# A change to a kernel

A Trainium2 kernel in raw Bass. Each change is traced through the code before it is run; then its result is given, and at the end why.

## The inputs

From the reference program:

~~~python
kernel_name = 'mk_adj_preln_d2_adj_512_1dd73d'
~~~

The reference program's inputs, by name, type and shape:

~~~text
x: float32 [128, 128, 512]
adj: float32 [128, 128, 128]
L0_gnn_W: float32 [8, 512, 64]
L0_gnn_b: float32 [8, 64]
L0_gnn_a_self: float32 [8, 64]
L0_gnn_a_neigh: float32 [8, 64]
L1_gnn_W1: float32 [1024, 512]
L1_gnn_b1: float32 [1024]
L1_gnn_gamma: float32 [1024]
L1_gnn_beta: float32 [1024]
L1_gnn_W2: float32 [512, 1024]
L1_gnn_b2: float32 [512]
~~~

## The kernel

This version passes the check below. Parts that the changes do not touch are left out, as marked.

~~~python
import concourse.bass as bass
from concourse import mybir
from contextlib import ExitStack
F32 = mybir.dt.float32
F32R = mybir.dt.float32r
ALU = mybir.AluOpType
ACT = mybir.ActivationFunctionType
X = mybir.AxisListType.X
P = 128
AHEAD = 5
UNROLL = 4
EPS = 1e-5
SLOPE = 0.2
ABSENT = -float(2 ** 36)
TINY = 1e-30
class Graph:
    def __init__(self, base, loop=None):
        self.base, self.loop = base, loop
    def plus(self, n):
        return Graph(self.base + n, self.loop)
    def within(self, total):
        return self.loop is not None or 0 <= self.base < total
    def slot(self, ring):
        return self.base % ring
    def has(self, back):
        return self.loop is not None or self.base >= back
    def count(self, back=0, per=1):
        n = (self.base + 1 - back) * per
        return n if self.loop is None else self.loop * (UNROLL * per) + n
    def uses(self, ring, per):
        n = (self.base // ring + 1) * per
        return n if self.loop is None else self.loop * (UNROLL // ring * per) + n
def turns(eng, turn, total, before={}):
    loops = (total - AHEAD - 3) // UNROLL
    for t in range(-AHEAD, 2):
        if t in before:
            before[t]()
        turn(Graph(t))
    with eng.Fori(0, loops) as k:
        for u in range(2, UNROLL + 2):
            turn(Graph(u, k))
    for t in range(2 + loops * UNROLL, total + 2):
        turn(Graph(t))
def gnn_two_layers(nc, x, xT, adj2, W0T, W0U, b0, a_diag, W1T, b1, gammaT, betaT, W2T, b2, out):
    NG, N, D = x.shape
    HEADS = b0.shape[0]
    UN = D // HEADS
    DH = W1T.shape[1]
    DC, HC = D // P, DH // P
    HALF = 512
    HH = HEADS // 2
    CB = HC // 2
    UE = UN + 1
    D2 = D // 2
    EW = 2 * HEADS
    SELF = HEADS + 2
    ROWS = HEADS + 1
    ctx = ExitStack()
    with ctx:
        def sb(name, shape, dt=F32):
            return ctx.enter_context(nc.sbuf_tensor(name, shape, dt))
        def sem(name):
            return ctx.enter_context(nc.semaphore(name))
# ... lines 64 to 66 left out
        raw = sb("raw", [P, 4, 4 * HALF])
        ident = sb("ident", [P, P])
# ... lines 69 to 75 left out
        b2_bc = sb("b2_bc", [P, D])
        t_bc = sb("t_bc", [P, D])
        gamma_beta = sb("gamma_beta", [P, 2, HC])
        x_in = sb("x_in", [P, 4, D])
        adj_in = sb("adj_in", [P, 4, 2, N])
        inc = sb("inc", [P, 2, 2, N])
        mask = sb("mask", [P, N])
# ... lines 83 to 86 left out
        G = sb("G", [P, 4, N + 2])
        G_hi, G_lo = sb("G_hi", [P, N], F32R), sb("G_lo", [P, N], F32R)
        st0 = sb("st0", [P, 6])
# ... lines 90 to 92 left out
        dev = raw[:, 3, DH:2 * DH]
# ... lines 94 to 97 left out
        xT_in = sb("xT_in", [P, 2, DC, N])
        xc = sb("xc", [P, DC, N])
        h0 = sb("h0", [P, DC, 2, N], F32R)
        feats = sb("feats", [P, 2, HEADS, UE])
        e_blk = sb("e_blk", [P, 32])
        mv0 = e_blk[:, HEADS:SELF]
        eT = sb("eT", [P, 32])
# ... lines 105 to 108 left out
        att = sb("att", [P, HEADS, N])
        att_low = sb("att_low", [P, HEADS, N])
        neg_max = sb("neg_max", [P, HEADS])
        attT = sb("attT", [P, HEADS, N])
        rden = sb("rden", [P, HEADS])
        x1 = sb("x1", [P, 2, D])
# ... lines 115 to 124 left out
        def bank(name, n=1):
            return ctx.enter_context(nc.psum_tensor(name, [P, n * HALF], F32))
        p_w1a = bank("p_w1a")
        p_w1b = bank("p_w1b")
        p_att = bank("p_att", 2)
# ... lines 130 to 133 left out
        o_sc = p_ta[:, :]
        p_G = p_tb[:, 0:N + 1]
        p_o = p_att[:, :].rearrange("p (b c) -> p b c", b=2)[:, :, 0:HH * UE].rearrange("p b (h u) -> p b h u", u=UE)
        s_in = [sem(f"s_in{i}") for i in range(4)]
        s_xT = [sem(f"s_xT{i}") for i in range(2)]
        s_out = [sem(f"s_out{i}") for i in range(2)]
        s_vectors, s_small = sem("s_vectors"), sem("s_small")
        s_raw = [sem(f"s_raw{i}") for i in range(5)]
# ... lines 142 to 144 left out
        k_hi, k_lo0, k_lo1, k_lo2 = sem("k_hi"), sem("k_lo0"), sem("k_lo1"), sem("k_lo2")
        k_sums, k_sums_sb, k_mean, k_mean_sb, k_cent = sem("k_sums"), sem("k_sums_sb"), sem("k_mean"), sem("k_mean_sb"), sem("k_cent")
        s_stats0, s_mv0, s_ve0, s_rs0, s_xc = (sem("s_" + n) for n in ("stats0", "mv0", "ve0", "rs0", "xc"))
        s_h0_hi, s_h0_lo, s_feats, s_feats_sb = (sem("s_" + n) for n in ("h0_hi", "h0_lo", "feats", "feats_sb"))
        s_e_blk, s_es_low, s_eT, s_en_out, s_en_bc, s_u = (sem("s_" + n) for n in ("e_blk", "es_low", "eT", "en_out", "en_bc", "u"))
        s_mask, s_max, s_neg_s, s_neg_m, s_shifts, s_att = (sem("s_" + n) for n in ("mask", "max", "neg_s", "neg_m", "shifts", "att"))
        s_exp, s_attT, s_attT_sb, s_o, s_rden, s_osc, s_x1 = (sem("s_" + n) for n in ("exp", "attT", "attT_sb", "o", "rden", "osc", "x1"))
        s_inc, s_sizes, s_row, s_cnt1, s_inv0, s_inv, s_beT, s_G, s_G_sb = (sem("s_" + n) for n in ("inc", "sizes", "row", "cnt1", "inv0", "inv", "beT", "G", "G_sb"))
        s_stats1, s_mv1, s_ve1, s_rs1, s_nm1, s_G_rs, s_h, s_hs, s_xh, s_rest = (sem("s_" + n) for n in ("stats1", "mv1", "ve1", "rs1", "nm1", "G_rs", "h", "hs", "xh", "rest"))
        s_hg, s_hg_hi, s_hg_lo, s_w1, s_pre, s_r = (sem("s_" + n) for n in ("hg", "hg_hi", "hg_lo", "w1", "pre", "r"))
        s_nm2a, s_nm2, s_sq2, s_ve2, s_rs2, s_rB, s_rB_out, s_rT, s_rT_hi, s_rT_lo = (sem("s_" + n) for n in ("nm2a", "nm2", "sq2", "ve2", "rs2", "rB", "rB_out", "rT", "rT_hi", "rT_lo"))
        s_w2, s_z, s_z_hi, s_z_lo, s_y, s_y_sb = (sem("s_" + n) for n in ("w2", "z", "z_hi", "z_lo", "y", "y_sb"))
        s_G_hi, s_G_lo = sem("s_G_hi"), sem("s_G_lo")
        en_rows = nc.dram_tensor("en_rows", [ROWS, N], F32, kind="Internal").ap()
        r_blocks = nc.dram_tensor("r_blocks", [P, DH], F32, kind="Internal").ap()
        block = ctx.enter_context(nc.Block())
        W0v, W1v, W2v = (w.rearrange("(c p) n -> p c n", p=P) for w in (W0T, W1T, W2T))
        PIECES = [
            (W0v, W0_hi[:, :, :, 0:D2], W0_lo[:, :, :, 0:D2]),
# ... lines 164 to 168 left out
        def piece(n):
            return raw[:, n % 4, :].rearrange("p (c n) -> p c n", c=4)
        def as_laid(n):
            return piece(n) if n else raw[:, 0, :].rearrange("p (c b n) -> p c b n", c=4, b=2)
        SMALL = 5
# ... lines 174 to 178 left out
        def _(sp):
            def nth(g):
                return g.base if g.loop is None else g.loop * UNROLL + g.base
            def load_x(g):
                sp.dma_start(x_in[:, g.slot(4), :], x[bass.ds(nth(g), 1), :, :].rearrange("a p d -> p (a d)")).then_inc(s_in[g.slot(4)], 16)
            def load_adj(g):
                if g.has(4):
                    sp.wait_ge(s_inc, g.count(4))
                    sp.wait_ge(s_mask, g.count(4))
                    sp.wait_ge(s_row, g.count(4))
                sp.dma_start(adj_in[:, g.slot(4), :, :], adj2[bass.ds(nth(g), 1), :, :, :].rearrange("a p t n -> p (a t) n")).then_inc(s_in[g.slot(4)], 16)
            def load(g):
                load_x(g)
                load_adj(g)
            def load_xT(g):
                if g.has(2):
                    sp.wait_ge(s_xc, g.count(2))
                sp.dma_start(xT_in[:, g.slot(2), :, :],
                             xT[bass.ds(nth(g), 1), :, :, :].rearrange("a p c n -> p (a c) n")).then_inc(s_xT[g.slot(2)], 16)
            def load_last_piece():
                sp.wait_ge(k_hi, 1)
                sp.wait_ge(k_lo0, 1)
                sp.dma_start(piece(4), PIECES[4][0]).then_inc(s_raw[4], 16)
            def bc(v, n):
                return v.rearrange("(a n) -> a n", a=1).broadcast_to([P, n])
            load(Graph(0))
            load_xT(Graph(0))
            sp.dma_start(a_sb[:, :, :, :], a_diag).then_inc(s_vectors, 16)
            load(Graph(1))
            def turn(t):
                g = t.plus(4)
                if g.within(NG) and (g.loop is not None or g.base >= 2):
                    load_xT(g)
                if t.plus(5).within(NG) and (t.loop is not None or t.base >= -1):
                    load_adj(t.plus(5))
                if g.within(NG + 2):
                    sp.wait_ge(s_eT, g.count())
                    for q in range(4):
                        sp.dma_start(en_rows[:, 32 * q:32 * (q + 1)], eT[32 * q:32 * q + ROWS, :]).then_inc(s_en_out, 16)
                    sp.wait_ge(s_en_out, g.count(per=64))
                    sp.dma_start(u[:, g.slot(2), :, :].rearrange("p h n -> p (h n)"),
                                 en_rows.rearrange("(a h) n -> a (h n)", a=1).broadcast_to([P, ROWS * N])).then_inc(s_en_bc, 16)
                g = t.plus(-2)
                if g.within(NG):
                    sp.wait_ge(s_y_sb, g.count())
                    sp.dma_start(out[bass.ds(nth(g), 1), :, :].rearrange("a p d -> p (a d)"), y[:, g.slot(2), :]).then_inc(s_out[g.slot(2)], 16)
                g = t
                if g.within(NG):
                    sp.wait_ge(s_rB, g.count())
                    sp.dma_start(r_blocks[:, :], rB).then_inc(s_rB_out, 16)
                    sp.wait_ge(s_rB_out, g.count(per=16))
                    for c in range(4):
                        sp.dma_start(rT[32 * c:32 * (c + 1), :].rearrange("a (k q b) -> a k q b", q=4, b=32),
                                     r_blocks.rearrange("(q a) (k c b) -> c a k q b", q=4, c=4, b=32)[c]).then_inc(s_rT, 16)
            def setup_rest():
                load_xT(Graph(1))
                sp.dma_start(b0_bc[:, :], bc(b0.rearrange("h u -> (h u)"), D)).then_inc(s_small, 16)
                sp.dma_start(gamma_beta[:, 0, :], gammaT).then_inc(s_small, 16)
                sp.dma_start(gamma_beta[:, 1, :], betaT).then_inc(s_small, 16)
                load(Graph(2))
                load(Graph(3))
                sp.dma_start(b1_bc[:, :], bc(b1, DH)).then_inc(s_small, 16)
                sp.dma_start(b2_bc[:, :], bc(b2, D)).then_inc(s_small, 16)
                load_last_piece()
            turns(sp, turn, NG, {-3: setup_rest})
            for i in range(2):
                sp.wait_ge(s_out[i], 16 * (NG // 2))
        @block.gpsimd
        def _(pool):
# ... lines 248 to 258 left out
            def rstd(g, mv, ve, rs, s_mv, s_ve, s_rs):
                pool.wait_ge(s_mv, g.count())
                nc.gpsimd.tensor_tensor(ve[:, :], mv[:, 1:2], eps[:, :], ALU.add).then_inc(s_ve, 1)
                pool.wait_ge(s_ve, g.count())
                nc.gpsimd.tensor_tensor(rs, ve[:, :], halfpow[:, :], ALU.pow).then_inc(s_rs, 1)
            def turn(t):
                g = t.plus(2)
                if g.within(NG):
                    pool.wait_ge(s_mask, g.count())
                    pool.wait_ge(s_en_bc, g.plus(2).count(per=16))
                    nc.gpsimd.tensor_tensor(u[:, g.slot(2), 0:HEADS, :], u[:, g.slot(2), 0:HEADS, :],
                                            mask[:, :].unsqueeze(1).broadcast_to([P, HEADS, N]), ALU.add).then_inc(s_u, 1)
                g = t.plus(4)
                if g.within(NG):
                    pool.wait_ge(s_xT[g.slot(2)], g.uses(2, 16))
                    pool.wait_ge(s_en_bc, g.count(per=16))
# ... lines 275 to 280 left out
                if g.within(NG):
                    if g.has(2):
                        pool.wait_ge(s_z, g.count(2))
                    pool.wait_ge(s_ve2, g.count())
                    nc.gpsimd.tensor_tensor(rs2[:, g.slot(2):g.slot(2) + 1], ve2[:, :], halfpow[:, :], ALU.pow).then_inc(s_rs2, 1)
                    s, s4 = g.slot(2), g.slot(4)
                    if g.plus(2).within(NG):
                        pool.wait_ge(s_shifts, g.plus(2).count())
                    pool.wait_ge(s_hs, g.count())
                    pool.wait_ge(s_x1, g.count())
                    nc.gpsimd.tensor_tensor(rest[s4], x1[:, s, :], rest[s4], ALU.add).then_inc(s_xh, 1)
# ... lines 292 to 316 left out
                                            ALU.subtract).then_inc(s_G_lo, 1)
                    pool.wait_ge(s_z_hi, g.count())
                    nc.gpsimd.tensor_tensor(z_lo[:, :], z[:, :], z_hi[:, :], ALU.subtract).then_inc(s_z_lo, 1)
                g = t.plus(5)
                if g.within(NG):
                    if g.has(1):
                        pool.wait_ge(s_rs0, g.count(1))
# ... lines 324 to 329 left out
        def _(act):
            def rounded(n):
                act.wait_ge(s_raw[n], 16)
                if n >= 3:
                    act.wait_ge(k_cent, n - 2)
                nc.scalar.activation(PIECES[n][1], as_laid(n), ACT.Copy).then_inc(k_hi, 1)
            def copy_sums():
                act.wait_ge(k_sums, 1)
                nc.scalar.activation(sums_sb[0:2, :], p_w1a[0:2, :], ACT.Copy).then_inc(k_sums_sb, 1)
            def copy_means():
                act.wait_ge(k_mean, 2)
                act.wait_ge(k_lo1, 2)
                nc.scalar.activation(mean_sb, p_w1a[:, :], ACT.Copy, scale=1.0 / DH).then_inc(k_mean_sb, 1)
                nc.scalar.activation(t_bc[:, :], p_tb[:, :], ACT.Copy).then_inc(k_mean_sb, 1)
# ... lines 344 to 350 left out
            def exps(g, half):
                act.wait_ge(s_shifts, g.count())
                if g.has(1):
                    act.wait_ge(s_attT, g.count(1))
                    act.wait_ge(s_att, g.count(1, per=2))
                for i in range(half * HH, (half + 1) * HH):
                    nc.scalar.activation(att[:, i, :], u[:, g.slot(2), i, :], ACT.Exp, bias=shifts[:, 0, i:i + 1])
                    last = nc.scalar.activation(att_low[:, i, :], u[:, g.slot(2), i, :], ACT.Exp, bias=shifts[:, 1, i:i + 1],
                                                scale=SLOPE)
                last.then_inc(s_exp, 1)
            def turn(t):
                if t.plus(1).within(NG):
                    exps(t.plus(1), 1)
                g = t.plus(3)
                if g.within(NG):
                    act.wait_ge(s_xc, g.count())
                    if g.has(1):
# ... lines 368 to 376 left out
                    if g.has(1):
                        act.wait_ge(s_nm2, g.count(1))
                    nc.scalar.activation(nm2a[:, :], sum2[:, 0:1], ACT.Copy, scale=-1.0 / DH).then_inc(s_nm2a, 1)
                g = t.plus(2)
                if g.within(NG):
                    act.wait_ge(s_in[g.slot(4)], g.uses(4, 32))
                    if g.has(1):
                        act.wait_ge(s_u, g.count(1))
                    nc.scalar.activation(mask[:, :], adj_in[:, g.slot(4), 0, :], ACT.Identity, bias=absent[:, :],
                                         scale=-ABSENT).then_inc(s_mask, 1)
                g = t
                if g.within(NG):
                    act.wait_ge(s_pre, g.count(per=2))
                    nc.scalar.activation(r[:, HALF:DH], r[:, HALF:DH], ACT.Relu, accum_out=sum2[:, 1:2]).then_inc(s_r, 1)
                g = t.plus(1)
                if g.within(NG):
                    act.wait_ge(s_attT, g.count())
                    if g.has(1):
                        act.wait_ge(s_o, g.count(1))
                    nc.scalar.activation(attT[:, :, :].rearrange("p h n -> p (h n)"), p_att[:, :],
                                         ACT.Copy).then_inc(s_attT_sb, 1)
                if t.base == -1:
                    copy_sums()
                if t.base == -1:
                    copy_means()
                g = t
                if g.within(NG):
# ... lines 404 to 410 left out
                    act.wait_ge(s_nm2, g.count())
                    if g.has(1):
                        act.wait_ge(s_ve2, g.count(1))
                    nc.scalar.activation(dev, r, ACT.Square, bias=nm2[:, :], accum_out=sq2[:, :]).then_inc(s_sq2, 1)
                g = t.plus(-1)
                if g.within(NG):
                    if g.has(1):
# ... lines 418 to 427 left out
                    act.wait_ge(s_rs1, g.count())
                    act.wait_ge(s_h, g.count())
                    nc.scalar.activation(rest[g.slot(4)], h[:, g.slot(2), :], ACT.Copy, scale=rs1[:, :]).then_inc(s_hs, 1)
                if t.plus(2).within(NG):
                    exps(t.plus(2), 0)
                g = t.plus(5)
                if g.within(NG) and (g.loop is not None or g.base >= 4):
                    act.wait_ge(s_x1, g.count(4))
                    n = g.base if g.loop is None else g.loop * UNROLL + g.base
                    act.dma_start(x_in[:, g.slot(4), :], x[bass.ds(n, 1), :, :].rearrange("a p d -> p (a d)")).then_inc(s_in[g.slot(4)], 16)
                g = t.plus(1)
                if g.within(NG):
                    act.wait_ge(s_nm1, g.count())
# ... lines 441 to 470 left out
            def setup_w1a():
                rounded(1)
            def setup_w1b():
                rounded(2)
            def setup_w2b():
                rounded(4)
            turns(act, turn, NG, {-2: setup_w1a, -1: setup_w1b, 0: setup_w2b})
        @block.vector
        def _(dve):
            nc.vector.memset(e_blk[:, :], 0.0).then_inc(k_e_pad, 1)
            dve.wait_ge(k_e_pad, 1)
            def rest_of(n, lo):
                dve.wait_ge(k_hi, n + 1)
                nc.vector.tensor_tensor(PIECES[n][2], as_laid(n), PIECES[n][1], ALU.subtract).then_inc(lo, 1)
            def setup_w0():
                rest_of(0, k_lo0)
                dve.wait_ge(k_wa, 1)
                nc.vector.tensor_copy(W0_hi[:, :, 0, D2:D2 + EW], wa_ps).then_inc(k_wa_hi, 1)
                dve.wait_ge(k_wa_hi, 1)
                nc.vector.tensor_tensor(W0_lo[:, :, 0, D2:D2 + EW], wa_ps, W0_hi[:, :, 0, D2:D2 + EW], ALU.subtract).then_inc(k_wa_lo, 1)
            def centre(m):
                for c in range(CB):
                    last = nc.vector.scalar_tensor_tensor(
                        piece(3 + m)[:, c, :], piece(3 + m)[:, c, :], gamma_beta[:, 0, m * CB + c:m * CB + c + 1],
                        mean_sb, ALU.mult, ALU.subtract)
                last.then_inc(k_cent, 1)
            def larger(g, half):
                dve.wait_ge(s_exp, g.count(per=2) - 1 + half)
                heads = slice(half * HH, (half + 1) * HH)
                nc.vector.tensor_tensor(att[:, heads, :], att[:, heads, :], att_low[:, heads, :], ALU.max).then_inc(s_att, 1)
            def feats_of(g, b, scale):
                nc.vector.scalar_tensor_tensor(feats[:, g.slot(2), b * HH:(b + 1) * HH, 0:UN],
                                               (p_fa, p_fb)[b][:, 0:D2].rearrange("p (h u) -> p h u", u=UN), scale,
                                               b0_bc[:, b * D2:(b + 1) * D2].rearrange("p (h u) -> p h u", u=UN),
                                               ALU.mult, ALU.add).then_inc(s_feats_sb, 1)
            def turn(t):
                g = t.plus(2)
                if g.within(NG):
                    dve.wait_ge(s_feats, g.count())
                    if g.base == 0:
# ... lines 511 to 518 left out
                                            ALU.mult).then_inc(s_e_blk, 1)
                    nc.vector.tensor_scalar(e_blk[:, SELF + HEADS:SELF + EW], p_fa[:, D2 + HEADS:D2 + EW], scale, SLOPE,
                                            ALU.mult, ALU.mult).then_inc(s_es_low, 1)
                    if g.has(2):
                        dve.wait_ge(s_o, g.count(2))
                    feats_of(g, 0, scale)
                m = t.plus(4)
                if m.within(NG + 2):
                    if g.within(NG):
                        dve.wait_ge(s_e_blk, g.count())
# ... lines 529 to 549 left out
                        dve.wait_ge(s_rB, g.count(1))
                    nc.vector.scalar_tensor_tensor(r[:, 0:HALF], p_w1a[:, :], inv[:, g.slot(4), 0:1],
                                                   b1_bc[:, 0:HALF], ALU.mult, ALU.add).then_inc(s_pre, 1)
                if t.plus(1).within(NG):
                    larger(t.plus(1), 1)
                g = t.plus(3)
                if g.within(NG):
                    dve.wait_ge(s_h0_hi, g.count())
                    nc.vector.scalar_tensor_tensor(h0[:, :, 1, :], xc[:, :, :], 0.0, h0[:, :, 0, :],
                                                   ALU.max, ALU.subtract).then_inc(s_h0_lo, 1)
                g = t.plus(2)
                if g.within(NG):
                    dve.wait_ge(s_in[g.slot(4)], g.uses(4, 32))
                    if g.has(2):
                        dve.wait_ge(s_G, g.count(2))
                        dve.wait_ge(s_beT, g.count(2))
# ... lines 566 to 605 left out
                    rest_of(1, k_lo1)
                g = t.plus(2)
                if g.within(NG):
                    dve.wait_ge(s_u, g.count())
                    nc.vector.reduce_max(neg_max[:, :], u[:, g.slot(2), 0:HEADS, :], X, negate=True).then_inc(s_max, 1)
                    dve.wait_ge(s_max, g.count())
                    nc.vector.tensor_tensor(neg_s[:, :], neg_max[:, :], e_blk[:, SELF:SELF + HEADS], ALU.subtract).then_inc(s_neg_s, 1)
# ... lines 613 to 630 left out
                if g.within(NG):
                    dve.wait_ge(s_osc, g.count())
                    if g.has(2):
                        dve.wait_ge(s_xh, g.count(2))
                    nc.vector.scalar_tensor_tensor(x1[:, s, :], o_sc, 0.0, x_in[:, g.slot(4), :],
                                                   ALU.max, ALU.add).then_inc(s_x1, 1)
                    dve.wait_ge(s_x1, g.count())
                    nc.vector.bn_stats(st1[:, :], x1[:, s, :]).then_inc(s_stats1, 1)
# ... lines 639 to 662 left out
                    dve.wait_ge(k_mean_sb, 2)
                    centre(0)
                    centre(1)
                if t.plus(2).within(NG):
                    larger(t.plus(2), 0)
                g = t.plus(-1)
                if g.within(NG):
                    dve.wait_ge(s_w2, g.count())
                    dve.wait_ge(s_rs2, g.count())
                    if g.has(1):
                        dve.wait_ge(s_z_lo, g.count(1))
                    nc.vector.scalar_tensor_tensor(z[:, :], p_w1a[:, :], rs2[:, g.slot(2):g.slot(2) + 1], t_bc[:, :],
                                                   ALU.mult, ALU.add).then_inc(s_z, 1)
                g = t.plus(5)
                if g.within(NG):
                    dve.wait_ge(s_in[g.slot(4)], g.uses(4, 32))
                    nc.vector.bn_stats(st0[:, :], x_in[:, g.slot(4), :]).then_inc(s_stats0, 1)
                    dve.wait_ge(s_stats0, g.count())
                    if g.has(1):
                        dve.wait_ge(s_ve0, g.count(1))
# ... lines 683 to 685 left out
                    nc.vector.tensor_tensor(hg_lo[:, :], p_w1b[:, :], hg_hi[:, :], ALU.subtract).then_inc(s_hg_lo, 1)
                if g.within(NG):
                    nc.vector.bn_aggr(mv0, st0[:, :]).then_inc(s_mv0, 1)
            turns(dve, turn, NG, {-3: setup_w0})
        @block.tensor
        def _(pe):
            mm = nc.tensor.matmul
# ... lines 693 to 700 left out
            def sums():
                pe.wait_ge(s_raw[3], 16)
                pe.wait_ge(s_raw[4], 16)
                pe.wait_ge(s_small, SMALL * 16)
                for c in range(HC):
                    last = mm(p_w1a[0:2, :], gamma_beta[:, :, c],
                              piece(3 + c // CB)[:, c % CB, :], start=c == 0, stop=c == HC - 1)
                last.then_inc(k_sums, 1)
            def spread():
                pe.wait_ge(k_sums_sb, 1)
                for row, dst in ((0, p_w1a), (1, p_tb)):
                    mm(dst[:, :], ident[0:2, row:row + 1].broadcast_to([2, P]), sums_sb[0:2, :],
                       start=True, stop=True).then_inc(k_mean, 1)
            def three(dst, hi, lo, w_hi, w_lo, first, final):
                mm(dst, hi, w_hi, start=first, stop=False)
                mm(dst, hi, w_lo, start=False, stop=False)
                return mm(dst, lo, w_hi, start=False, stop=final)
            def high(dst, hi, w_hi, w_lo, first):
                mm(dst, hi, w_hi, start=first, stop=False)
                mm(dst, hi, w_lo, start=False, stop=False)
            def low(dst, lo, w_hi, final):
                return mm(dst, lo, w_hi, start=False, stop=final)
            def part(c):
                return slice(c * P, (c + 1) * P)
            def hidden(g, half, dst):
                n = slice(half * HALF, (half + 1) * HALF)
                for c in range(DC):
                    high(dst[:, :], hg_hi[:, part(c)], W1_hi[:, c, n], W1_lo[:, c, n], c == 0)
                pe.wait_ge(s_hg_lo, g.count())
                for c in range(DC):
                    last = low(dst[:, :], hg_lo[:, part(c)], W1_hi[:, c, n], c == DC - 1)
                last.then_inc(s_w1, 1)
            def features(c, b):
                dst, n = ((p_fa, D2 + EW), (p_fb, D2))[b]
                return three(dst[:, 0:n], h0[:, c, 0, :], h0[:, c, 1, :], W0_hi[:, c, b, 0:n], W0_lo[:, c, b, 0:n], c == 0, c == DC - 1)
            def transposes(dst, src, s):
                for c in range(HALF // P):
                    last = nc.tensor.transpose(dst[:, c * P:(c + 1) * P], src[:, c * P:(c + 1) * P], ident[:, :])
                last.then_inc(s, 1)
            def turn(t):
# ... lines 741 to 752 left out
                        pe.wait_ge(s_G_sb, g.plus(3).count())
                    three(p_tb[:, :], G_hi[:, :], G_lo[:, :], z_hi[:, :], z_lo[:, :],
                          True, True).then_inc(s_y, 1)
                g = t.plus(1)
                if g.within(NG):
                    pe.wait_ge(s_att, g.count(per=2))
                    if g.has(1):
                        pe.wait_ge(s_osc, g.count(1))
                    for i in range(HEADS):
                        last = nc.tensor.transpose(p_att[:, i * N:(i + 1) * N], att[:, i, :], ident[:, :])
                    last.then_inc(s_attT, 1)
                g = t.plus(3)
                if g.within(NG):
                    pe.wait_ge(s_h0_lo, g.count())
                    if g.base == 0:
# ... lines 768 to 773 left out
                        features(c, 1)
                g = t.plus(1)
                if g.within(NG):
                    pe.wait_ge(s_attT_sb, g.count())
                    pe.wait_ge(s_feats_sb, g.count(per=2))
                    for i in range(HEADS):
                        last = mm(p_o[:, i // HH, i % HH, :], attT[:, i, :], feats[:, g.slot(2), i, :], start=True, stop=True)
                    last.then_inc(s_o, 1)
                if t.base == -1:
                    pe.wait_ge(s_G_sb, 1)
# ... lines 784 to 794 left out
                    for c in range(HC):
                        last = low(p_w1a[:, :], rT_lo[:, part(c)], W2_hi[:, c, :], c == HC - 1)
                    last.then_inc(s_w2, 1)
                g = t.plus(3)
                if g.within(NG):
                    features(2, 0)
                g = t.plus(1)
# ... lines 802 to 807 left out
                        last = mm(p_w1b[:, c * P:(c + 1) * P], h[:, g.slot(2), c * P:(c + 1) * P], G_rs[:, :],
                                  start=True, stop=True)
                    last.then_inc(s_hg, 1)
                g = t.plus(3)
                if g.within(NG):
                    features(2, 1)
                    features(3, 0)
# ... lines 815 to 826 left out
            def setup_w1():
                pe.wait_ge(k_lo1, 2)
                pe.wait_ge(k_mean_sb, 2)
            turns(pe, turn, NG, {-1: sums, 0: setup_w1})
_INS = ["x", "xT", "adj2", "W0T", "W0U", "b0", "a_diag", "W1T", "b1", "gammaT", "betaT", "W2T", "b2"]
def kernel(x, adj, L0_gnn_W, L0_gnn_b, L0_gnn_a_self, L0_gnn_a_neigh, L1_gnn_W1, L1_gnn_b1, L1_gnn_gamma,
# ... lines 833 to 855 left out
    for name in _INS:
        a = np.ascontiguousarray(laid[name])
        arrays[f"in_{name}"] = a
        args.append(nc.dram_tensor(f"in_{name}", a.shape, mybir.dt.from_np(a.dtype), kind="ExternalInput").ap())
    out = nc.dram_tensor("out", arrays["in_x"].shape, F32, kind="ExternalOutput").ap()
# ... lines 861 to 864 left out
~~~

## The check

Each version is built for the chip and then run in the instruction-level simulator with its race detector on. The run must end, and the outputs must be finite and agree with the reference within bounds. A version can fail by a data race, a semaphore race, a deadlock, NaN or inf, wrong values, a read of memory that it has not written, or a refusal by the build. The simulator fills memory that was never written with NaN and refuses most reads of bytes that still belong to an earlier tile.

## Change 1, to the kernel above

~~~diff
--- before.py
+++ after.py
@@ -7,7 +7,7 @@
 ACT = mybir.ActivationFunctionType
 X = mybir.AxisListType.X
 P = 128
-AHEAD = 5
+AHEAD = 6
 UNROLL = 4
 EPS = 1e-5
 SLOPE = 0.2
@@ -76,7 +76,8 @@
         b2_bc = sb("b2_bc", [P, D])
         t_bc = sb("t_bc", [P, D])
         gamma_beta = sb("gamma_beta", [P, 2, HC])
-        x_in = sb("x_in", [P, 4, D])
+        x_in = sb("x_in", [P, 2, D])
+        x_res = sb("x_res", [P, 2, D])
         adj_in = sb("adj_in", [P, 4, 2, N])
         inc = sb("inc", [P, 2, 2, N])
         mask = sb("mask", [P, N])
@@ -98,7 +99,7 @@
         xT_in = sb("xT_in", [P, 2, DC, N])
         xc = sb("xc", [P, DC, N])
         h0 = sb("h0", [P, DC, 2, N], F32R)
-        feats = sb("feats", [P, 2, HEADS, UE])
+        feats = sb("feats", [P, 4, HEADS, UE])
         e_blk = sb("e_blk", [P, 32])
         mv0 = e_blk[:, HEADS:SELF]
         eT = sb("eT", [P, 32])
@@ -135,6 +136,8 @@
         p_G = p_tb[:, 0:N + 1]
         p_o = p_att[:, :].rearrange("p (b c) -> p b c", b=2)[:, :, 0:HH * UE].rearrange("p b (h u) -> p b h u", u=UE)
         s_in = [sem(f"s_in{i}") for i in range(4)]
+        s_xin = [sem(f"s_xin{i}") for i in range(2)]
+        s_res = [sem(f"s_res{i}") for i in range(2)]
         s_xT = [sem(f"s_xT{i}") for i in range(2)]
         s_out = [sem(f"s_out{i}") for i in range(2)]
         s_vectors, s_small = sem("s_vectors"), sem("s_small")
@@ -148,7 +151,7 @@
         s_h0_hi, s_h0_lo, s_feats, s_feats_sb = (sem("s_" + n) for n in ("h0_hi", "h0_lo", "feats", "feats_sb"))
         s_e_blk, s_es_low, s_eT, s_en_out, s_en_bc, s_u = (sem("s_" + n) for n in ("e_blk", "es_low", "eT", "en_out", "en_bc", "u"))
         s_mask, s_max, s_neg_s, s_neg_m, s_shifts, s_att = (sem("s_" + n) for n in ("mask", "max", "neg_s", "neg_m", "shifts", "att"))
-        s_exp, s_attT, s_attT_sb, s_o, s_rden, s_osc, s_x1 = (sem("s_" + n) for n in ("exp", "attT", "attT_sb", "o", "rden", "osc", "x1"))
+        s_exp, s_attB, s_attB_out, s_attT, s_o, s_rden, s_osc, s_x1 = (sem("s_" + n) for n in ("exp", "attB", "attB_out", "attT", "o", "rden", "osc", "x1"))
         s_inc, s_sizes, s_row, s_cnt1, s_inv0, s_inv, s_beT, s_G, s_G_sb = (sem("s_" + n) for n in ("inc", "sizes", "row", "cnt1", "inv0", "inv", "beT", "G", "G_sb"))
         s_stats1, s_mv1, s_ve1, s_rs1, s_nm1, s_G_rs, s_h, s_hs, s_xh, s_rest = (sem("s_" + n) for n in ("stats1", "mv1", "ve1", "rs1", "nm1", "G_rs", "h", "hs", "xh", "rest"))
         s_hg, s_hg_hi, s_hg_lo, s_w1, s_pre, s_r = (sem("s_" + n) for n in ("hg", "hg_hi", "hg_lo", "w1", "pre", "r"))
@@ -157,6 +160,9 @@
         s_G_hi, s_G_lo = sem("s_G_hi"), sem("s_G_lo")
         en_rows = nc.dram_tensor("en_rows", [ROWS, N], F32, kind="Internal").ap()
         r_blocks = nc.dram_tensor("r_blocks", [P, DH], F32, kind="Internal").ap()
+        att_blocks = nc.dram_tensor("att_blocks", [P, HEADS * N], F32, kind="Internal").ap()
+        def attB(g):
+            return raw[:, 1, 0:DH] if g.loop is None and g.base < 2 else dev
         block = ctx.enter_context(nc.Block())
         W0v, W1v, W2v = (w.rearrange("(c p) n -> p c n", p=P) for w in (W0T, W1T, W2T))
         PIECES = [
@@ -180,7 +186,7 @@
             def nth(g):
                 return g.base if g.loop is None else g.loop * UNROLL + g.base
             def load_x(g):
-                sp.dma_start(x_in[:, g.slot(4), :], x[bass.ds(nth(g), 1), :, :].rearrange("a p d -> p (a d)")).then_inc(s_in[g.slot(4)], 16)
+                sp.dma_start(x_in[:, g.slot(2), :], x[bass.ds(nth(g), 1), :, :].rearrange("a p d -> p (a d)")).then_inc(s_xin[g.slot(2)], 16)
             def load_adj(g):
                 if g.has(4):
                     sp.wait_ge(s_inc, g.count(4))
@@ -206,7 +212,7 @@
             sp.dma_start(a_sb[:, :, :, :], a_diag).then_inc(s_vectors, 16)
             load(Graph(1))
             def turn(t):
-                g = t.plus(4)
+                g = t.plus(5)
                 if g.within(NG) and (g.loop is not None or g.base >= 2):
                     load_xT(g)
                 if t.plus(5).within(NG) and (t.loop is not None or t.base >= -1):
@@ -226,21 +232,35 @@
                 if g.within(NG):
                     sp.wait_ge(s_rB, g.count())
                     sp.dma_start(r_blocks[:, :], rB).then_inc(s_rB_out, 16)
+                g = t.plus(2)
+                if g.within(NG):
+                    sp.wait_ge(s_attB, g.count())
+                    sp.dma_start(att_blocks[:, :], attB(g)).then_inc(s_attB_out, 16)
+                g = t
+                if g.within(NG):
                     sp.wait_ge(s_rB_out, g.count(per=16))
                     for c in range(4):
                         sp.dma_start(rT[32 * c:32 * (c + 1), :].rearrange("a (k q b) -> a k q b", q=4, b=32),
                                      r_blocks.rearrange("(q a) (k c b) -> c a k q b", q=4, c=4, b=32)[c]).then_inc(s_rT, 16)
+                g = t.plus(2)
+                if g.within(NG):
+                    sp.wait_ge(s_attB_out, g.count(per=16))
+                    if g.has(1):
+                        sp.wait_ge(s_o, g.count(1))
+                    for c in range(4):
+                        sp.dma_start(attT[32 * c:32 * (c + 1), :, :].rearrange("a k (q b) -> a k q b", b=32),
+                                     att_blocks.rearrange("(q a) (k c b) -> c a k q b", q=4, c=4, b=32)[c]).then_inc(s_attT, 16)
             def setup_rest():
                 load_xT(Graph(1))
                 sp.dma_start(b0_bc[:, :], bc(b0.rearrange("h u -> (h u)"), D)).then_inc(s_small, 16)
                 sp.dma_start(gamma_beta[:, 0, :], gammaT).then_inc(s_small, 16)
                 sp.dma_start(gamma_beta[:, 1, :], betaT).then_inc(s_small, 16)
-                load(Graph(2))
-                load(Graph(3))
+                load_adj(Graph(2))
+                load_adj(Graph(3))
                 sp.dma_start(b1_bc[:, :], bc(b1, DH)).then_inc(s_small, 16)
                 sp.dma_start(b2_bc[:, :], bc(b2, D)).then_inc(s_small, 16)
                 load_last_piece()
-            turns(sp, turn, NG, {-3: setup_rest})
+            turns(sp, turn, NG, {-4: setup_rest})
             for i in range(2):
                 sp.wait_ge(s_out[i], 16 * (NG // 2))
         @block.gpsimd
@@ -262,13 +282,13 @@
                 pool.wait_ge(s_ve, g.count())
                 nc.gpsimd.tensor_tensor(rs, ve[:, :], halfpow[:, :], ALU.pow).then_inc(s_rs, 1)
             def turn(t):
-                g = t.plus(2)
+                g = t.plus(3)
                 if g.within(NG):
                     pool.wait_ge(s_mask, g.count())
                     pool.wait_ge(s_en_bc, g.plus(2).count(per=16))
                     nc.gpsimd.tensor_tensor(u[:, g.slot(2), 0:HEADS, :], u[:, g.slot(2), 0:HEADS, :],
                                             mask[:, :].unsqueeze(1).broadcast_to([P, HEADS, N]), ALU.add).then_inc(s_u, 1)
-                g = t.plus(4)
+                g = t.plus(5)
                 if g.within(NG):
                     pool.wait_ge(s_xT[g.slot(2)], g.uses(2, 16))
                     pool.wait_ge(s_en_bc, g.count(per=16))
@@ -284,8 +304,8 @@
                     pool.wait_ge(s_ve2, g.count())
                     nc.gpsimd.tensor_tensor(rs2[:, g.slot(2):g.slot(2) + 1], ve2[:, :], halfpow[:, :], ALU.pow).then_inc(s_rs2, 1)
                     s, s4 = g.slot(2), g.slot(4)
-                    if g.plus(2).within(NG):
-                        pool.wait_ge(s_shifts, g.plus(2).count())
+                    if g.plus(3).within(NG):
+                        pool.wait_ge(s_shifts, g.plus(3).count())
                     pool.wait_ge(s_hs, g.count())
                     pool.wait_ge(s_x1, g.count())
                     nc.gpsimd.tensor_tensor(rest[s4], x1[:, s, :], rest[s4], ALU.add).then_inc(s_xh, 1)
@@ -317,7 +337,7 @@
                                             ALU.subtract).then_inc(s_G_lo, 1)
                     pool.wait_ge(s_z_hi, g.count())
                     nc.gpsimd.tensor_tensor(z_lo[:, :], z[:, :], z_hi[:, :], ALU.subtract).then_inc(s_z_lo, 1)
-                g = t.plus(5)
+                g = t.plus(6)
                 if g.within(NG):
                     if g.has(1):
                         pool.wait_ge(s_rs0, g.count(1))
@@ -351,7 +371,7 @@
             def exps(g, half):
                 act.wait_ge(s_shifts, g.count())
                 if g.has(1):
-                    act.wait_ge(s_attT, g.count(1))
+                    act.wait_ge(s_attB, g.count(1))
                     act.wait_ge(s_att, g.count(1, per=2))
                 for i in range(half * HH, (half + 1) * HH):
                     nc.scalar.activation(att[:, i, :], u[:, g.slot(2), i, :], ACT.Exp, bias=shifts[:, 0, i:i + 1])
@@ -359,9 +379,9 @@
                                                 scale=SLOPE)
                 last.then_inc(s_exp, 1)
             def turn(t):
-                if t.plus(1).within(NG):
-                    exps(t.plus(1), 1)
-                g = t.plus(3)
+                if t.plus(2).within(NG):
+                    exps(t.plus(2), 1)
+                g = t.plus(4)
                 if g.within(NG):
                     act.wait_ge(s_xc, g.count())
                     if g.has(1):
@@ -377,9 +397,9 @@
                     if g.has(1):
                         act.wait_ge(s_nm2, g.count(1))
                     nc.scalar.activation(nm2a[:, :], sum2[:, 0:1], ACT.Copy, scale=-1.0 / DH).then_inc(s_nm2a, 1)
-                g = t.plus(2)
-                if g.within(NG):
-                    act.wait_ge(s_in[g.slot(4)], g.uses(4, 32))
+                g = t.plus(3)
+                if g.within(NG):
+                    act.wait_ge(s_in[g.slot(4)], g.uses(4, 16))
                     if g.has(1):
                         act.wait_ge(s_u, g.count(1))
                     nc.scalar.activation(mask[:, :], adj_in[:, g.slot(4), 0, :], ACT.Identity, bias=absent[:, :],
@@ -388,13 +408,6 @@
                 if g.within(NG):
                     act.wait_ge(s_pre, g.count(per=2))
                     nc.scalar.activation(r[:, HALF:DH], r[:, HALF:DH], ACT.Relu, accum_out=sum2[:, 1:2]).then_inc(s_r, 1)
-                g = t.plus(1)
-                if g.within(NG):
-                    act.wait_ge(s_attT, g.count())
-                    if g.has(1):
-                        act.wait_ge(s_o, g.count(1))
-                    nc.scalar.activation(attT[:, :, :].rearrange("p h n -> p (h n)"), p_att[:, :],
-                                         ACT.Copy).then_inc(s_attT_sb, 1)
                 if t.base == -1:
                     copy_sums()
                 if t.base == -1:
@@ -411,6 +424,7 @@
                     act.wait_ge(s_nm2, g.count())
                     if g.has(1):
                         act.wait_ge(s_ve2, g.count(1))
+                        act.wait_ge(s_attB_out, g.plus(1).count(per=16))
                     nc.scalar.activation(dev, r, ACT.Square, bias=nm2[:, :], accum_out=sq2[:, :]).then_inc(s_sq2, 1)
                 g = t.plus(-1)
                 if g.within(NG):
@@ -428,13 +442,20 @@
                     act.wait_ge(s_rs1, g.count())
                     act.wait_ge(s_h, g.count())
                     nc.scalar.activation(rest[g.slot(4)], h[:, g.slot(2), :], ACT.Copy, scale=rs1[:, :]).then_inc(s_hs, 1)
-                if t.plus(2).within(NG):
-                    exps(t.plus(2), 0)
-                g = t.plus(5)
-                if g.within(NG) and (g.loop is not None or g.base >= 4):
-                    act.wait_ge(s_x1, g.count(4))
+                if t.plus(3).within(NG):
+                    exps(t.plus(3), 0)
+                def row(g):
                     n = g.base if g.loop is None else g.loop * UNROLL + g.base
-                    act.dma_start(x_in[:, g.slot(4), :], x[bass.ds(n, 1), :, :].rearrange("a p d -> p (a d)")).then_inc(s_in[g.slot(4)], 16)
+                    return x[bass.ds(n, 1), :, :].rearrange("a p d -> p (a d)")
+                g = t.plus(7)
+                if g.within(NG) and (g.loop is not None or g.base >= 2):
+                    act.wait_ge(s_stats0, g.count(2))
+                    act.dma_start(x_in[:, g.slot(2), :], row(g)).then_inc(s_xin[g.slot(2)], 16)
+                g = t.plus(3)
+                if g.within(NG):
+                    if g.has(2):
+                        act.wait_ge(s_x1, g.count(2))
+                    act.dma_start(x_res[:, g.slot(2), :], row(g)).then_inc(s_res[g.slot(2)], 16)
                 g = t.plus(1)
                 if g.within(NG):
                     act.wait_ge(s_nm1, g.count())
@@ -499,12 +520,12 @@
                 heads = slice(half * HH, (half + 1) * HH)
                 nc.vector.tensor_tensor(att[:, heads, :], att[:, heads, :], att_low[:, heads, :], ALU.max).then_inc(s_att, 1)
             def feats_of(g, b, scale):
-                nc.vector.scalar_tensor_tensor(feats[:, g.slot(2), b * HH:(b + 1) * HH, 0:UN],
+                nc.vector.scalar_tensor_tensor(feats[:, g.slot(4), b * HH:(b + 1) * HH, 0:UN],
                                                (p_fa, p_fb)[b][:, 0:D2].rearrange("p (h u) -> p h u", u=UN), scale,
                                                b0_bc[:, b * D2:(b + 1) * D2].rearrange("p (h u) -> p h u", u=UN),
                                                ALU.mult, ALU.add).then_inc(s_feats_sb, 1)
             def turn(t):
-                g = t.plus(2)
+                g = t.plus(3)
                 if g.within(NG):
                     dve.wait_ge(s_feats, g.count())
                     if g.base == 0:
@@ -519,10 +540,10 @@
                                             ALU.mult).then_inc(s_e_blk, 1)
                     nc.vector.tensor_scalar(e_blk[:, SELF + HEADS:SELF + EW], p_fa[:, D2 + HEADS:D2 + EW], scale, SLOPE,
                                             ALU.mult, ALU.mult).then_inc(s_es_low, 1)
-                    if g.has(2):
-                        dve.wait_ge(s_o, g.count(2))
+                    if g.has(4):
+                        dve.wait_ge(s_o, g.count(4))
                     feats_of(g, 0, scale)
-                m = t.plus(4)
+                m = t.plus(5)
                 if m.within(NG + 2):
                     if g.within(NG):
                         dve.wait_ge(s_e_blk, g.count())
@@ -550,16 +571,16 @@
                         dve.wait_ge(s_rB, g.count(1))
                     nc.vector.scalar_tensor_tensor(r[:, 0:HALF], p_w1a[:, :], inv[:, g.slot(4), 0:1],
                                                    b1_bc[:, 0:HALF], ALU.mult, ALU.add).then_inc(s_pre, 1)
-                if t.plus(1).within(NG):
-                    larger(t.plus(1), 1)
-                g = t.plus(3)
+                if t.plus(2).within(NG):
+                    larger(t.plus(2), 1)
+                g = t.plus(4)
                 if g.within(NG):
                     dve.wait_ge(s_h0_hi, g.count())
                     nc.vector.scalar_tensor_tensor(h0[:, :, 1, :], xc[:, :, :], 0.0, h0[:, :, 0, :],
                                                    ALU.max, ALU.subtract).then_inc(s_h0_lo, 1)
                 g = t.plus(2)
                 if g.within(NG):
-                    dve.wait_ge(s_in[g.slot(4)], g.uses(4, 32))
+                    dve.wait_ge(s_in[g.slot(4)], g.uses(4, 16))
                     if g.has(2):
                         dve.wait_ge(s_G, g.count(2))
                         dve.wait_ge(s_beT, g.count(2))
@@ -606,6 +627,16 @@
                     rest_of(1, k_lo1)
                 g = t.plus(2)
                 if g.within(NG):
+                    dve.wait_ge(s_att, g.count(per=2))
+                    if g.base == 0:
+                        dve.wait_ge(k_lo1, 1)
+                    if g.has(1):
+                        dve.wait_ge(s_attB_out, g.count(1, per=16))
+                    if t.within(NG):
+                        dve.wait_ge(s_sq2, t.count())
+                    nc.vector.transpose(attB(g), att[:, :, :].rearrange("p h n -> p (h n)")).then_inc(s_attB, 1)
+                g = t.plus(3)
+                if g.within(NG):
                     dve.wait_ge(s_u, g.count())
                     nc.vector.reduce_max(neg_max[:, :], u[:, g.slot(2), 0:HEADS, :], X, negate=True).then_inc(s_max, 1)
                     dve.wait_ge(s_max, g.count())
@@ -632,7 +663,8 @@
                     dve.wait_ge(s_osc, g.count())
                     if g.has(2):
                         dve.wait_ge(s_xh, g.count(2))
-                    nc.vector.scalar_tensor_tensor(x1[:, s, :], o_sc, 0.0, x_in[:, g.slot(4), :],
+                    dve.wait_ge(s_res[s], g.uses(2, 16))
+                    nc.vector.scalar_tensor_tensor(x1[:, s, :], o_sc, 0.0, x_res[:, s, :],
                                                    ALU.max, ALU.add).then_inc(s_x1, 1)
                     dve.wait_ge(s_x1, g.count())
                     nc.vector.bn_stats(st1[:, :], x1[:, s, :]).then_inc(s_stats1, 1)
@@ -663,8 +695,8 @@
                     dve.wait_ge(k_mean_sb, 2)
                     centre(0)
                     centre(1)
-                if t.plus(2).within(NG):
-                    larger(t.plus(2), 0)
+                if t.plus(3).within(NG):
+                    larger(t.plus(3), 0)
                 g = t.plus(-1)
                 if g.within(NG):
                     dve.wait_ge(s_w2, g.count())
@@ -673,10 +705,10 @@
                         dve.wait_ge(s_z_lo, g.count(1))
                     nc.vector.scalar_tensor_tensor(z[:, :], p_w1a[:, :], rs2[:, g.slot(2):g.slot(2) + 1], t_bc[:, :],
                                                    ALU.mult, ALU.add).then_inc(s_z, 1)
-                g = t.plus(5)
-                if g.within(NG):
-                    dve.wait_ge(s_in[g.slot(4)], g.uses(4, 32))
-                    nc.vector.bn_stats(st0[:, :], x_in[:, g.slot(4), :]).then_inc(s_stats0, 1)
+                g = t.plus(6)
+                if g.within(NG):
+                    dve.wait_ge(s_xin[g.slot(2)], g.uses(2, 16))
+                    nc.vector.bn_stats(st0[:, :], x_in[:, g.slot(2), :]).then_inc(s_stats0, 1)
                     dve.wait_ge(s_stats0, g.count())
                     if g.has(1):
                         dve.wait_ge(s_ve0, g.count(1))
@@ -686,7 +718,7 @@
                     nc.vector.tensor_tensor(hg_lo[:, :], p_w1b[:, :], hg_hi[:, :], ALU.subtract).then_inc(s_hg_lo, 1)
                 if g.within(NG):
                     nc.vector.bn_aggr(mv0, st0[:, :]).then_inc(s_mv0, 1)
-            turns(dve, turn, NG, {-3: setup_w0})
+            turns(dve, turn, NG, {-4: setup_w0})
         @block.tensor
         def _(pe):
             mm = nc.tensor.matmul
@@ -753,15 +785,7 @@
                         pe.wait_ge(s_G_sb, g.plus(3).count())
                     three(p_tb[:, :], G_hi[:, :], G_lo[:, :], z_hi[:, :], z_lo[:, :],
                           True, True).then_inc(s_y, 1)
-                g = t.plus(1)
-                if g.within(NG):
-                    pe.wait_ge(s_att, g.count(per=2))
-                    if g.has(1):
-                        pe.wait_ge(s_osc, g.count(1))
-                    for i in range(HEADS):
-                        last = nc.tensor.transpose(p_att[:, i * N:(i + 1) * N], att[:, i, :], ident[:, :])
-                    last.then_inc(s_attT, 1)
-                g = t.plus(3)
+                g = t.plus(4)
                 if g.within(NG):
                     pe.wait_ge(s_h0_lo, g.count())
                     if g.base == 0:
@@ -774,10 +798,12 @@
                         features(c, 1)
                 g = t.plus(1)
                 if g.within(NG):
-                    pe.wait_ge(s_attT_sb, g.count())
+                    pe.wait_ge(s_attT, g.count(per=64))
+                    if g.has(1):
+                        pe.wait_ge(s_osc, g.count(1))
                     pe.wait_ge(s_feats_sb, g.count(per=2))
                     for i in range(HEADS):
-                        last = mm(p_o[:, i // HH, i % HH, :], attT[:, i, :], feats[:, g.slot(2), i, :], start=True, stop=True)
+                        last = mm(p_o[:, i // HH, i % HH, :], attT[:, i, :], feats[:, g.slot(4), i, :], start=True, stop=True)
                     last.then_inc(s_o, 1)
                 if t.base == -1:
                     pe.wait_ge(s_G_sb, 1)
@@ -795,7 +821,7 @@
                     for c in range(HC):
                         last = low(p_w1a[:, :], rT_lo[:, part(c)], W2_hi[:, c, :], c == HC - 1)
                     last.then_inc(s_w2, 1)
-                g = t.plus(3)
+                g = t.plus(4)
                 if g.within(NG):
                     features(2, 0)
                 g = t.plus(1)
@@ -808,7 +834,7 @@
                         last = mm(p_w1b[:, c * P:(c + 1) * P], h[:, g.slot(2), c * P:(c + 1) * P], G_rs[:, :],
                                   start=True, stop=True)
                     last.then_inc(s_hg, 1)
-                g = t.plus(3)
+                g = t.plus(4)
                 if g.within(NG):
                     features(2, 1)
                     features(3, 0)
~~~

### Trace

1. Hunks in order.
- `AHEAD` 5 to 6: the first turn is -6 and the loop bound moves.
- `x_in` 4 to 2 slots, new `x_res` 2 slots, `feats` 2 to 4 slots.
- New `s_xin`, `s_res`, `s_attB`, `s_attB_out`. `s_attT` now counts DMAs and `s_attT_sb` goes.
- New DRAM `att_blocks`; `attB(g)` is `raw[:, 1, 0:DH]` for graphs 0 and 1, else `dev`.
- SP: xT, eT and `u` stages move to t+5; new `att_blocks` write and four `attT` reads; setup moves to -4.
- Pool: mask add t+3, xc t+5, rstd t+6.
- Act: exps (t+2,1) and (t+3,0), h0 t+4, mask t+3; the `attT` copy goes; new x loads and an `s_attB_out` wait before Square.
- DVE: early stages move one turn on; new `nc.vector.transpose` for t+2; `x_res` feeds x1.
- PE: features t+4; the att transposes go; o waits `s_attT`.

2. Loop bounds. `loops = (total - AHEAD - 3) // UNROLL` gives 4*loops <= NG-9, so the last looped turn is at most NG-8. The furthest looped index is `t.plus(7)`, at most NG-1. In bounds.

3. x_in. SP loads graphs 0 and 1. Act at t=-5 loads graph 2 after `s_stats0` >= 1; in general graph t+7 waits for the stats of t+5, which DVE does in turn t-1. Graph 2 waits `uses(2,16)` = 32 on `s_xin[0]`. In the loop the step is 4//2*16 = 32, as two loads a trip give. Closed.

4. x_res. Graph t+3 is loaded after `act.wait_ge(s_x1, g.count(2))`, that is x1 of t+1, the slot's last reader. The old code waited for that same graph (t+5 less 4) at that place, so no new dependence on Act appears. DVE waits `s_res[s]` at `uses(2,16)`. Closed.

5. `s_in` now gets 16 a graph; the printed mask and inc waits both use `uses(4, 16)`. Slot reuse waits `s_inc`, `s_mask` and `s_row` of graph t+1. Closed for printed lines.

6. The shifted `u` chain. SP writes `u` for m=t+5 over the slot graph t+1 used. Act's `exps(t+1,1)` runs in turn t-1; DVE waits its `s_exp` in `larger` there, then makes eT in turn t, whose `s_eT` SP awaits. Ordered. The mask add uses `g.plus(2)` = t+5, the same m.

7. Is the new transpose arithmetically right? VectorE transposes 32x32 blocks only. `attB[32q+a, 128k+32c+b]` = att[32q+b, 128k+32c+a]. The DMA puts it at `attT[32c+a, k, 32q+b]`, which is the full transpose per head. With N=128 and HEADS=8, HEADS*N = 1024 = DH, so shapes agree. Each `attT` graph earns 4*16 = 64, matching `g.count(per=64)`.

8. Buffer `attB`. Graph 0 at turn -2 and graph 1 at -1 use `raw[:, 1]`, after `k_lo1` >= 1, which follows `rounded(1)` and the subtract. The guard on the `rest_of(1, k_lo1)` line is left out, as are the other views of `raw`. Graph 2 at turn 0 uses `dev`, after `s_sq2` >= 1. Act's Square of graph 1 waits `s_attB_out` >= 48, graph 2's copy out. In the middle, Square(t) waits copy t+1 and transpose(t+2) waits Square(t). Both directions are covered.

9. Can these waits form a cycle? At turn t, DVE transpose(t+2) needs `larger(t+2,1)` earlier in its queue, `s_attB_out` for t+1 from SP turn t-1, and Square(t), which Act issues before `exps(t+3,0)`. That exps then needs `s_attB` of t+2. SP issues the rT loads before it waits `s_o` of t+1, and o(t+1) needs attT from SP turn t-1. No cycle in the printed lines; the producer of `s_nm2` is left out.

10. `attT` and `feats`. The `attT` DMAs for t+2 wait `s_o` of t+1, its last reader. feats(t+3) waits `s_o` of t-1 through `g.count(4)`. The moved `s_osc` wait now guards `p_o` on PE. The memset of the ones column is left out. feats grows by 2*8*65*4 = 4160 bytes; the total cannot be formed.

11. `att_blocks` is a single DRAM buffer. It is written by `sp.dma_start(att_blocks[:, :], attB(g))` and read by four DMAs counted in `s_attT`. SP turn t issues the reads for t+2. SP turn t+1 issues the write for t+3 after `sp.wait_ge(s_attB, g.count())`. Does anything before that write wait for `s_attT` = 64*(t+3)? SP itself has no such wait; its `s_o` wait for t+2 stands after the write.

12. Follow it with numbers. Turn -2 issues the four reads of graph 0 (`s_attT` to 64). Turn -1 writes `att_blocks` for graph 1 once `s_attB` >= 2. The only printed wait for `s_attT` >= 64 is PE's, before o(0) in turn -1. `s_attB` = 2 comes from DVE's transpose of graph 1, whose waits are `s_att` >= 4, `k_lo1` (graph 0 only) and `s_attB_out` >= 16. None names `s_attT` or `s_o`. `s_attB_out` covers the earlier write, not the reads.

13. Is there an indirect path? `s_att` comes from exps, which wait `s_shifts`, `s_attB` and `s_att`. Act's wait on `s_x1` of t+2 in turn t+1 comes after Square(t+1) and after `exps(t+3,1)`. On DVE, x1(t+2) stands after the transpose. On PE in turn t+1, features of t+5 precede o(t+2), and features(2..3) for t+4 were issued in turn t. The `feats` wait reaches only graph t. A wait for `s_o` of t+2 on DVE, for `rden`, would close this if it stood before the transpose; that line is left out, so its place is unknown.

14. Does the shared SP queue order them? The Trainium skill's DMA page says that two DMAs on one queue are ordered neither in completion nor across the 16 engines, and that a dependent one needs the completion semaphore. The reads could still be outstanding when the write is issued, so this is an unordered read and write of one DRAM tensor.

15. Weighing. Slots, counts, the transpose layout and `dev` sharing close on printed lines. The reuse of `att_blocks` does not: nothing printed joins the end of the `attT` reads to the next write. The first place would be graph 1's write at turn -1. Unseen `raw` views and the `rden` wait leave doubt. The forecast is a data race on `att_blocks`, with a pass possible if the unseen DVE wait comes early.

Verdict before the run: it fails with a data race (chance of passing: 48 in 100).

### Result

The version failed with a data race.

~~~text
RaceCondition: Single-core race (core 0)
WRITE(att_blocks) without proper synchronization with prior op READ(att_blocks) that updates s_attT to 16, but this WRITE only waited on s_attT >= 0. Both are SDMA packets (numbered per (queue, engine) ring, over the whole run, in the order their producers registered them): prior is packets on HWDGE queue of SP (qSPDynamicHW) engines 0,1,2,3,4,5,6,7,8,9,10,11,12,13,14,15 (#38 on engine 0); current is packets on HWDGE queue of SP (qSPDynamicHW) engines 0,1,2,3,4,5,6,7,8,9,10,11,12,13,14,15 (#49 on engine 0): the two DMAs spray these bytes over their engines differently (or the simulator does no [cut]
Prior Instruction I-104 :  SP DMACopy wait:S[s_attB_out]>=16 out=[dt.float32@attT_set:[[1024, 32], [32, 32], [1, 32]]] in=[dt.float32@att_blocks_set:[[128, 256], [32768, 4], [1, 32]]] queue=qSPDynamicHW mode=Copy oob_is_err=True cce_op=AluOpType.bypass single_packet=False ant_dge_precooked=False  update:S[s_attT]+=16
Current Instruction I-122 :  SP DMACopy wait:S[s_attB]>=2 out=[dt.float32@att_blocks_set:[[1024, 128], [1, 1024]]] in=[dt.float32@raw_set+2048:[[8192, 128], [1, 1024]]] queue=qSPDynamicHW mode=Copy oob_is_err=True cce_op=AluOpType.bypass single_packet=False ant_dge_precooked=True  update:S[s_attB_out]+=16
~~~

## Trying a fix

Steps 11 and 12 found it: I-104 is graph 0's read counted by `s_attT`, and I-122, waiting `s_attB` >= 2, writes graph 1. A second slip: Square of graph NG-1 waits `s_attB_out` >= 16*(NG+1), but NG copies give 16*NG; it is mended too.

~~~diff
--- before.py
+++ after.py
@@ -236,4 +236,6 @@
                 if g.within(NG):
                     sp.wait_ge(s_attB, g.count())
+                    if g.has(1):
+                        sp.wait_ge(s_attT, g.count(1, per=64))
                     sp.dma_start(att_blocks[:, :], attB(g)).then_inc(s_attB_out, 16)
                 g = t
@@ -425,5 +427,6 @@
                     if g.has(1):
                         act.wait_ge(s_ve2, g.count(1))
-                        act.wait_ge(s_attB_out, g.plus(1).count(per=16))
+                        if g.plus(1).within(NG):
+                            act.wait_ge(s_attB_out, g.plus(1).count(per=16))
                     nc.scalar.activation(dev, r, ACT.Square, bias=nm2[:, :], accum_out=sq2[:, :]).then_inc(s_sq2, 1)
                 g = t.plus(-1)
~~~

Graph 1's write now waits for `s_attT` >= 64, all four reads of graph 0, and later graphs step by 64. Those reads were issued a turn earlier on SP, so the wait closes no cycle. The last Square has no later copy to await; its predecessor already waited for the last one. Left-out views of `raw` and their guards remain the main risk. A pass is more likely than not. Chance of passing: 77 in 100.

The patched version passed the check.

The run confirms the patched version under the simulator; it was not run on a chip. The patch cures the race. SP's later `rT` reads now also stand behind the `s_attT` wait. Two `att_blocks` slots would likely serve too: SP awaits `s_o` of graph t before issuing graph t+1's reads, two graphs ahead of the slot's reuse. No run tested the Square guard alone; it rests on the count.

## Why change 1 failed

The deciding rule is on the Trainium skill's DMA page: nothing orders DMAs across the 16 engines, and the order a kernel author has is a wait for the full completion count. On one ring a later write does come after an earlier read, but a DMA's packets may be spread over rings. Before the change the attention weights passed through PSUM, with `s_attT` and `s_attT_sb` between PE and Act, and no DRAM buffer held them. A chip could overwrite blocks before they are read and yield wrong attention weights (not run).

The second fault has its own rule: a wait can pass only if the program makes all the increments it asks for. No graph follows NG-1, so nothing supplies the last 16.

The trace in hindsight. The forecast of the trace was right; steps 11 and 12 decided it. Step 8 is false at the last graph: "Both directions are covered". Step 15 repeats it: "Slots, counts, the transpose layout and `dev` sharing close". By the count, Act would wait for ever there, behind the race (not run alone); the patched version's guard removes that wait. Step 13 left the unseen `rden` wait open; "s_attT >= 0" settles that nothing ordered the reported pair. Step 14 is too broad for one ring, where a later write follows an earlier read, but its conclusion holds across engines. Step 7's HEADS=8 and N=128 follow from the printed input shapes, and the message's rows of 1024 agree with their product.

To carry over. When a change stages data through a single DRAM buffer, check that the next write is ordered after the full completion count of the reads, by its own wait or through a chain of waits, and not only after the earlier write. When a wait names the next graph, evaluate it at the last graph.
